# A change to a kernel

A Trainium2 kernel in raw Bass. Each change is traced through the code before it is run; then its result is given, and at the end why.

## The inputs

From the reference program:

~~~python
kernel_name = 'mk_adaln_attn_ffn_d1_seqx_r4_a67d91'
~~~

The reference program's inputs, by name, type and shape:

~~~text
x: float32 [32, 64, 256]
fside_Bx8_0: float32 [32, 8]
condB_sharedgateprob: float32 [32]
itok_B_0_2: int32 [32]
L0_cond_Wg: float32 [8, 256, 1024]
L0_cond_Wu: float32 [8, 256, 1024]
L0_cond_Wd: float32 [8, 1024, 256]
L0_cond_Sg: float32 [256, 1024]
L0_cond_Su: float32 [256, 1024]
L0_cond_Sd: float32 [1024, 256]
L0_attn_W_qkv: float32 [256, 768]
L0_attn_b_qkv: float32 [768]
L0_attn_W_out: float32 [256, 256]
L0_attn_b_out: float32 [256]
L0_attn_w_sur: float32 [256]
L0_attn_b_sur: float32 []
L0_attn_threshold: float32 []
L0_cond2_wi: float32 [5, 256, 1024]
L0_cond2_wo: float32 [5, 1024, 256]
L0_cond2_swi: float32 [2, 256, 1024]
L0_cond2_swo: float32 [2, 1024, 256]
L0_cond2_g1: float32 [768, 256]
L0_cond2_g2: float32 [256, 3]
L0_ffn_ln1_w: float32 [256]
L0_ffn_ln1_b: float32 [256]
L0_ffn_ln2_w: float32 [256]
L0_ffn_ln2_b: float32 [256]
L0_ffn_conv_w: float32 [256, 1, 3]
L0_ffn_attn_w: float32 [256, 768]
L0_ffn_proj_w: float32 [256, 256]
L0_ffn_router_w: float32 [256, 4]
L0_ffn_expert_wv: float32 [4, 256, 2048]
L0_ffn_expert_proj: float32 [4, 1024, 256]
~~~

## The kernel

This version passes the check below. Parts that the changes do not touch are left out, as marked.

~~~python
from contextlib import ExitStack
import numpy as np
import concourse.bass as bass
from concourse import mybir
F32 = mybir.dt.float32
F32R = mybir.dt.float32r
BF16 = mybir.dt.bfloat16
I32 = mybir.dt.int32
ALU = mybir.AluOpType
ACT = mybir.ActivationFunctionType
AX_X = mybir.AxisListType.X
P = 128
B, T, D = 32, 64, 256
N = B * T
KC = D // P
H, DH = 16, 16
F = 1024
FC = F // P
TW = 512
TT = N // TW
# ... lines 21 to 23 left out
E_COND, E_TYPE, E_SHARED, E_MOE = 8, 5, 2, 4
SLOT = 256
# ... lines 26 to 60 left out
def aligned(at):
    return (at + 31) // 32 * 32
# ... lines 63 to 71 left out
class ExpertStage:
    def __init__(self, nc, ctx, tag, ups):
        self.up = ctx.enter_context(nc.sbuf_tensor(f"{tag}_stage_up", [P, ups, KC, F], F32))
        self.down = ctx.enter_context(nc.sbuf_tensor(f"{tag}_stage_dn", [P, FC, D], F32))
        self.up_loaded = ctx.enter_context(nc.semaphore(f"{tag}_up_loaded"))
        self.dn_loaded = ctx.enter_context(nc.semaphore(f"{tag}_dn_loaded"))
        self.head_loaded = ctx.enter_context(nc.semaphore(f"{tag}_head_loaded"))
    def load_up(self, sp, sources):
        for j, src in enumerate(sources):
            sp.dma_start(self.up[:, j], src).then_inc(self.up_loaded, 16)
    def load_up_head(self, eng, sources):
        for j, src in enumerate(sources):
            eng.dma_start(self.up[:, j, :, 0:HEAD * P], src[:, :, 0:HEAD * P]).then_inc(self.head_loaded, 16)
    def load_up_rest(self, eng, sources):
        for j, src in enumerate(sources):
# ... lines 87 to 125 left out
class PairStage:
    HEAD = 2 * P
    def __init__(self, nc, ctx, room):
        self.up = nc.alloc_sbuf_tensor_at("cond_stage_up", [P, 2, KC, F], F32, offset=room)
        self.down = nc.alloc_sbuf_tensor_at("cond_stage_dn", [P, FC, D], F32, offset=room + 4 * 2 * KC * F)
        self.head_loaded, self.up_loaded, self.dn_loaded = (ctx.enter_context(nc.semaphore(f"pair_{n}"))
                                                            for n in ("head_loaded", "up_loaded", "dn_loaded"))
    def load_up(self, eng, sources):
        for u, src in enumerate(sources):
            eng.dma_start(self.up[:, u], src).then_inc(self.up_loaded, 16)
    def load_up_first(self, eng, sources):
        for u, src in enumerate(sources):
            eng.dma_start(self.up[:, u, :, 0:self.HEAD], src[:, :, 0:self.HEAD]).then_inc(self.head_loaded, 16)
        for u, src in enumerate(sources):
# ... lines 140 to 142 left out
def paired_experts(nc, m, x, saved, stage, experts, hyp):
    E, J, PAIRS = E_COND + 1, FC // 2, TT // 2
    CY = J * PAIRS
    UPS = 2
    A11, A12, A22, S2, S3, S4, S1 = range(7)
    B11, B21, B22, T1, T2, T3, T4 = range(7)
    sem = StageSemaphores(nc, "cond")
    ident_loaded, const_loaded, small_loaded = sem("ident_loaded"), sem("const_loaded"), sem("small_loaded")
    x_loaded = [sem(f"x_loaded{t}") for t in range(TT)]
    turned, raw_by_act, raw_by_dve = sem("x_turned"), sem("raw_by_act"), sem("raw_by_dve")
    spilled = [sem(f"spilled{p}") for p in range(PAIRS)]
    t_made, t_chain, x_rounded, x_lo_dve, x_lo_pool, zeroed = (
# ... lines 155 to 160 stand in the diff
    dn_done, gated, y_taken, gate_steps = sem("dn_done"), sem("gated"), sem("y_taken"), sem("gate_steps")
    rows = x.rearrange("b t d -> (b t) d").rearrange("(i p) d -> p i d", p=P)
    flat = m.sumT.rearrange("p c n -> p (c n)")
    x_tok = flat.rearrange("p (i d) -> p i d", d=D)
    raw = [flat[:, p * KC * 2 * TW:(p + 1) * KC * 2 * TW].rearrange("p (k n) -> p k n", k=KC) for p in range(PAIRS)]
# ... lines 166 to 168 left out
    with ExitStack() as s:
        sb = lambda name, shape, dt=F32: s.enter_context(nc.sbuf_tensor(f"cond_{name}", shape, dt))
        IN_X = KC * N // (2 * TW)
        xa = nc.alloc_sbuf_tensor_at("cond_x_hi_first", [P, IN_X, 2 * TW], F32R, offset=m.xT_at)
        xb = sb("x_hi", [P, 7 - IN_X, 2 * TW], F32R)
# ... lines 174 to 180 stand in the diff
        y_ps = [[m.bank[4], m.bank[5]], [m.bank[6], m.bank[7]]]
        LEFT, RIGHT = 0, 1
# ... lines 183 to 189 stand in the diff
        def raw_tasks(e, c, first, last, raws):
            if c == 0 and not first:
                raws(e, 3)
            elif c >= 5 and not last:
                raws(e + 1, c - 5)
        def sum_tasks(e, c, first, last, sums):
            if c < 2 and not first:
                sums(e, c + 2)
            elif c > 5 and not last:
# ... lines 199 to 204 left out
        with nc.Block() as block:
            @block.sync
            def _(sp):
# ... lines 208 to 213 left out
                for p in range(PAIRS):
                    sp.wait_ge(raw_by_act, 2 * (p + 1))
                    sp.wait_ge(raw_by_dve, 2 * (p + 1))
                    sp.dma_start(saved.rearrange("p (k n) -> p k n", k=KC)[:, :, both(p)], raw[p]).then_inc(spilled[p], 16)
                def load(e, of):
                    sp.wait_ge(up_ready, J * e)
                    stage.load_up(sp, (of[0], of[1]))
                    sp.wait_ge(dn_ready, J * e)
# ... lines 222 to 224 left out
                load(E - 1, experts(E - 1))
                sp.wait_ge(up_ready, J * E)
                sp.wait_ge(dn_ready, J * E)
                hyp.load(sp)
# ... lines 229 to 239 stand in the diff
                    if p == 0 and side == RIGHT and d == 0:
                        pe.wait_ge(dn_ready, J * e + j + 1)
                    if d == 0:
                        pe.wait_ge(h_ready, 4 * g + (2 if side == RIGHT else 4))
                    if j == 0 and not (isinstance(ph, int) and ph == 0):
                        pe.wait_ge(y_taken, 4 * (ph - 1) + (0 if side == RIGHT else 2) + d + 1)
                    for r in range(2):
                        tile = out[11 + 10 * r + side]
                        for k, (w, xs) in enumerate(((d_hi, h_hi), (d_hi, h_lo), (d_lo, h_hi))):
                            ins = pe.matmul(y_ps[side][d], w[:, 2 * j + r, d * P:(d + 1) * P], xs[:, tile],
                                            start=(j == 0 and r == 0 and k == 0), stop=(j == J - 1 and r == 1 and k == 2))
                    ins.then_inc(dn_done, 1)
                def turn(t, k):
                    for i in range(TW // P):
                        ins = pe.transpose(y_ps[t % 2][k][:, i * P:(i + 1) * P], x_tok[:, t * (TW // P) + i, k * P:(k + 1) * P], m.ident)
                    ins.then_inc(turned, 1)
# ... lines 256 to 317 stand in the diff
                        down(E - 1, CY - 1, side, d)
            @block.scalar
            def _(act):
                copy = lambda dst, src: act.activation(dst, src, ACT.Copy)
                def raws(e, j):
                    if isinstance(e, int) and e == 0:
                        if j < 2:
                            act.wait_ge(stage.up_loaded if j else stage.head_loaded, 16 * UPS)
                    else:
                        if j == 0:
                            act.wait_ge(stage.up_loaded, 16 * UPS * (e + 1))
                        act.wait_ge(p4_done, 2 * (CY * (e - 1) + J + j) + 2)
                    copy(w_hi[:, j, :, A11:A12 + 1], raw_up[:, :, :, upper(j)])
                    copy(w_hi[:, j, :, A22], raw_up[:, :, 1, lower(j)]).then_inc(w_rounded, 1)
                def sums(e, j):
                    act.wait_ge(w_summed, 4 * (J * e + j) + 4)
                    copy(w_hi[:, j, :, S2:S1 + 1].rearrange("p u (k s) n -> p u k (s n)", k=KC), raw_up[:, :, :, pair(j)]).then_inc(sums_rounded, 1)
                    round_down(e, j)
                def round_down(e, j):
                    if j == 0:
                        act.wait_ge(stage.dn_loaded, 16 * (e + 1))
                    if not (isinstance(e, int) and e == 0):
                        act.wait_ge(dn_done, 4 * (CY * (e - 1) + J + j) + 4)
                    copy(d_hi[:, 2 * j:2 * j + 2], raw_dn[:, 2 * j:2 * j + 2]).then_inc(dn_rounded, 1)
                def keep(e, c, u):
# ... lines 343 to 355 stand in the diff
                    act.wait_ge(ready, 2 * (CY * e + c) + 1)
                    act.activation(h[:, tile], src, ACT.Silu).then_inc(silu_done, 1)
                def round_hidden(e, c, which, n):
                    g = CY * e + c
                    tile = out[which]
                    act.wait_ge(h_made, 4 * g + tile + 1)
                    if not (isinstance(g, int) and g == 0):
                        act.wait_ge(dn_done, 4 * (g - 1) + (2 if which % 10 == 2 else 4))
                    copy(h_hi[:, tile], h[:, tile]).then_inc(h_rounded, 1)
                def round_x(p, i, n):
                    src = raw[p][:, i:i + n, sides[0]] if i < B22 else raw[p][:, 1:2, sides[1]] if i == B22 else t_room[p][:, i - T1:i - T1 + n]
# ... lines 367 to 391 stand in the diff
                            if c < J - 1:
                                sums(0, c + 1)
                            if c < J - 2:
                                raws(0, c + 2)
                            if c == 1:
                                act.wait_ge(raw_by_dve, 4)
                                round_x(1, B11, 2)
                                round_x(1, B22, 1)
                            if c == 2:
                                act.wait_ge(t_made, 8)
                                round_x(1, T1, 1)
                                round_x(1, T2, 2)
                                round_x(1, T4, 1)
                        sum_tasks(e, c, first, last, sums)
                        if last and c == 4:
# ... lines 407 to 431 stand in the diff
            @block.vector
            def _(dve):
                def keep_raw(p, t):
# ... lines 435 to 450 stand in the diff
                    dve.wait_ge(ready, 2 * g + 2)
                    dve.wait_ge(silu_done, 4 * g + tile + 1)
                    dve.tensor_tensor(h[:, tile], h[:, tile], src, ALU.mult).then_inc(h_made, 1)
                def split(e, c, which, n):
                    tile = out[which]
                    dve.wait_ge(h_rounded, 4 * (CY * e + c) + n)
                    dve.tensor_tensor(h_lo[:, tile], h[:, tile], h_hi[:, tile], ALU.subtract).then_inc(h_ready, 1)
                def take(e, p, side, first):
                    for d in range(KC):
# ... lines 460 to 462 left out
                        y, tok = y_ps[side][d], slice(t * TW, (t + 1) * TW)
# ... lines 464 to 469 left out
                        dve.tensor_tensor(m.sumT[:, d, tok], m.sumT[:, d, tok], y, ALU.add).then_inc(y_taken, 1)
                def gates():
# ... lines 472 to 476 left out
                                      m.not_shared[:].unsqueeze(1).to_broadcast([P, E_COND, B]), ALU.mult).then_inc(gate_steps, 1)
                    dve.tensor_scalar(m.neg_b_sur[:], m.b_sur[:], -1.0, None, ALU.mult)
                    dve.tensor_scalar(m.type_in[:], m.type_id[:], 0.0, float(E_TYPE - 1), ALU.max, ALU.min).then_inc(gate_steps, 1)
# ... lines 480 to 499 stand in the diff
                        if first and c == 1:
                            gates()
                        if first and c == J:
                            dve.wait_ge(zeroed, KC)
# ... lines 504 to 536 stand in the diff
                take(E - 1, 1, RIGHT, False)
# ... lines 538 to 548 stand in the diff
                    pool.wait_ge(w_summed, n + 2)
                    pool.tensor_tensor(at(0, upper), at(1, lower), at(0, upper), ALU.subtract).then_inc(w_summed, 1)
                    pool.wait_ge(w_summed, n + 3)
                    pool.tensor_tensor(at(1, upper), at(1, upper), at(0, upper), ALU.subtract).then_inc(w_summed, 1)
# ... lines 553 to 555 left out
                def split_sums(e, j):
                    pool.wait_ge(sums_rounded, J * e + j + 1)
                    pool.tensor_tensor(w_lo[:, j, :, S2:S1 + 1].rearrange("p u (k s) n -> p u k (s n)", k=KC), raw_up[:, :, :, pair(j)],
                                       w_hi[:, j, :, S2:S1 + 1].rearrange("p u (k s) n -> p u k (s n)", k=KC), ALU.subtract).then_inc(up_ready, 1)
                def split_down(e, j):
                    pool.wait_ge(dn_rounded, J * e + j + 1)
                    pool.tensor_tensor(d_lo[:, 2 * j:2 * j + 2], raw_dn[:, 2 * j:2 * j + 2], d_hi[:, 2 * j:2 * j + 2],
                                       ALU.subtract).then_inc(dn_ready, 1)
# ... lines 564 to 570 stand in the diff
                    pool.tensor_tensor(tm[:, 2], low[:, 1, sides[1]], low[:, 0, sides[1]], ALU.subtract).then_inc(t_made, 1)
                    pool.wait_ge(t_chain, 1)
                    pool.tensor_tensor(tm[:, 1], low[:, 1, sides[1]], tm[:, 0], ALU.subtract).then_inc(t_chain, 1)
# ... lines 574 to 586 stand in the diff
                t_right()
                raws(0, 2)
                split_sums(0, 2)
                split_down(0, 2)
                split_x(B11, 2, 2)
                split_x(B22, 1, 3)
                raws(0, 3)
                split_sums(0, 3)
                split_down(0, 3)
                split_x(T1, 1, 4)
                split_x(T2, 2, 6)
# ... lines 598 to 647 left out
def ffn(nc, m, tag, swiglu, groups, gate, targets, x_hi, x_lo, stage, beside):
    n = sum(g[0] for g in groups)
    ups = 2 if swiglu else 1
    sem = StageSemaphores(nc, tag)
# ... lines 652 to 656 left out
    h_rounded, h_ready = sem("h_rounded"), sem("h_ready")
    up_free = sem("up_free") if swiglu else h_ready
    gated, summed = sem("gated"), sem("summed")
    with ExitStack() as s:
        sb = lambda name, shape, dt=F32: s.enter_context(nc.sbuf_tensor(f"{tag}_{name}", shape, dt))
        w_hi = sb("w_hi", [P, ups, KC, F], F32R)
        w_lo = sb("w_lo", [P, ups, KC, F], F32R)
# ... lines 664 to 666 left out
        HB = 4
        h_hi = sb("h_hi", [P, HB, TW], F32R)
        h_lo = sb("h_lo", [P, HB, TW], F32R)
        if swiglu:
            silu, h = sb("silu", [P, 2, TW]), sb("h", [P, 2, TW])
# ... lines 672 to 674 left out
        y_ps = [[m.bank[4], m.bank[5]], [m.bank[6], m.bank[7]]]
        with nc.Block() as block:
            @block.sync
            def _(sp):
                beside.sync_early(sp)
                done = 0
# ... lines 681 to 720 left out
            def _(pe):
                def up_step(e, st):
# ... lines 723 to 726 left out
                    tok = slice(tt * TW, (tt + 1) * TW)
# ... lines 728 to 776 left out
            def _(act):
# ... lines 778 to 793 left out
                def round_hidden(e, st):
                    act.wait_ge(up_free, STEPS * e + st + 3)
                    act.activation(h_hi[:, st % HB], h[:, st % 2], ACT.Copy).then_inc(h_rounded, 1)
# ... lines 797 to 840 left out
            def _(dve):
# ... lines 842 to 857 left out
                def take(e, tt, target):
                    dve.wait_ge(dn_done, STEPS * e + FC * (tt + 1))
                    tok = slice(tt * TW, (tt + 1) * TW)
# ... lines 861 to 902 left out
                done = 0
# ... lines 904 to 917 left out
class AttentionWeights:
    def __init__(self, nc, m, ctx, raw, tag, w_qkv, w_out, b_qkv=None, b_out=None, w_sur=None, side=None):
        sb = lambda name, shape, dt=F32: ctx.enter_context(nc.sbuf_tensor(f"{tag}_{name}", shape, dt, side=side))
# ... lines 921 to 944 left out
        self.loaded, self.rounded, self.ready = (ctx.enter_context(nc.semaphore(f"{tag}_weights_{name}"))
# ... lines 946 to 958 left out
        for dst, src in self.loads:
# ... lines 960 to 962 left out
        sb = lambda name, shape: ctx.enter_context(nc.sbuf_tensor(f"router_{name}", shape, F32))
# ... lines 964 to 974 left out
        for dst, src in self.loads:
# ... lines 976 to 992 left out
    both = slice(n // 2 * 2 * P, (n // 2 + 1) * 2 * P)
    half = slice(n % 2 * T // 2, (n % 2 + 1) * T // 2)
    return xT[:, c, both].rearrange("p (s t) -> p s t", t=T)[:, :, half]
def hyper_units(nc, m, tag, resT, qk, v_blk, space, spike, wo, bo):
    QK, GH, HP, VW, S = 2 * D, H // 4, H // 2, DH + 1, T // 2
# ... lines 998 to 1006 left out
    last = max(lag.values())
    sem = StageSemaphores(nc, tag)
    stretched, turned, k_turned, q_taken, k_blocked = (
        sem(n) for n in ("stretched", "turned", "k_turned", "q_taken", "k_blocked"))
    scored, clamped, root_squared, root_logged, rooted = (
        sem(n) for n in ("scored", "clamped", "root_squared", "root_logged", "rooted"))
# ... lines 1013 to 1016 left out
    with ExitStack() as s2:
# ... lines 1018 to 1026 left out
        y_ps = m.bank[6][:, 0:H * VW]
# ... lines 1028 to 1041 left out
        with nc.Block() as block:
            @block.tensor
            def _(pe):
                def turn(i, q):
                    pe.wait_ge(stretched, i + 1)
                    chunk = lambda n: x[:, q, n * P:(n + 1) * P]
                    wait(pe, k_blocked, i)
                    for c in range(KC):
                        ins = pe.transpose(kT_ps[:, c * P:(c + 1) * P], chunk(KC + c), m.ident)
                    ins.then_inc(k_turned, 1)
                    wait(pe, q_taken, i)
                    for c in range(KC):
                        ins = pe.transpose(qT_ps[:, c * P:(c + 1) * P], chunk(c), m.ident)
                    ins.then_inc(turned, 1)
# ... lines 1056 to 1113 left out
            def _(act):
                copy = lambda dst, src: act.activation(dst, src, ACT.Copy)
# ... lines 1116 to 1201 left out
def attention(nc, m, tag, hyper, srcT, resT, w, router=None, stored=None):
    QK, GH = 2 * D, H // 4
    HP = H // 2
    VW = DH + 1
# ... lines 1206 to 1209 left out
    with ExitStack() as s:
        sb = lambda name, shape, dt=F32: s.enter_context(nc.sbuf_tensor(f"{tag}_{name}", shape, dt))
# ... lines 1212 to 1214 left out
        if hyper:
            bias, bo, ws = w.bias, w.bo, w.ws
            spike = sb("spike", [P, NP])
            space = sb("space", [P, NP, 2 * H])
        sem = StageSemaphores(nc, tag + "_in")
# ... lines 1220 to 1482 left out
        last = max(lag.values())
        sem = StageSemaphores(nc, tag)
        stretched, turned, k_turned, q_taken, k_blocked = (
# ... lines 1486 to 1498 left out
        with ExitStack() as s2:
# ... lines 1500 to 1512 left out
            y_ps = m.bank[6][:, 0:H * VW]
# ... lines 1514 to 1533 left out
            with nc.Block() as block:
# ... lines 1535 to 1557 left out
                def _(pe):
                    def turn(i, q, nth):
                        if hyper:
                            pe.wait_ge(stretched, i + 1)
                        else:
                            pe.wait_ge(brought[q], 16 * (nth + 1))
                        chunk = lambda n: x[:, q, n * P:(n + 1) * P]
                        wait(pe, k_blocked, i)
                        if not hyper:
                            wait(pe, kept, i + lag["turn"] - lag["route"])
                        for c in range(KC):
                            ins = pe.transpose(kT_ps[:, c * P:(c + 1) * P], chunk(KC + c), m.ident)
                        ins.then_inc(k_turned, 1)
                        wait(pe, q_taken, i)
                        if not hyper:
                            wait(pe, h_taken, i + lag["turn"] - lag["h_turn"] + 1)
                        for c in range(KC):
                            ins = pe.transpose(qT_ps[:, c * P:(c + 1) * P], chunk(c), m.ident)
                        ins.then_inc(turned, 1)
# ... lines 1577 to 1704 left out
                def _(dve):
# ... lines 1706 to 1763 left out
                    def keep(i, q, nth):
                        dve.wait_ge(routed, i + 1)
                        dve.tensor_copy(router.logits[:, bass.ds(i, 1)].rearrange("p o e -> p (o e)"), lg_ps).then_inc(kept, 1)
# ... lines 1767 to 1811 left out
        sb = lambda name, shape: ctx.enter_context(nc.sbuf_tensor(f"join_{name}", shape, F32, side="right"))
# ... lines 1813 to 1819 left out
        for dst, src in self.loads:
            sp.dma_start(dst[:], src, allow_slow_non_contiguous=True).then_inc(self.loaded, 16)
def join(nc, m, eo_rows, sent, sumT, s0, s1, gate, rope):
    sem = StageSemaphores(nc, "join")
# ... lines 1824 to 1827 left out
    turned, scaled, mix_steps, mixed = sem("turned"), sem("scaled"), sem("mix_steps"), sem("mixed")
# ... lines 1829 to 1835 left out
    with ExitStack() as s:
        sb = lambda name, shape: s.enter_context(nc.sbuf_tensor(f"join_{name}", shape, F32))
        y, first = sb("y", [P, NP, D]), sb("first", [B, D])
# ... lines 1839 to 1855 left out
        with nc.Block() as block:
# ... lines 1857 to 1871 left out
            def _(pe):
# ... lines 1873 to 1890 left out
                def turn(t):
                    pe.wait_ge(row_loaded[t], 16)
                    if t >= 2:
                        pe.wait_ge(scaled, t - 1)
                    for i in range(SUB):
                        for c in range(KC):
                            ins = pe.transpose(eo_ps[t % 2][:, c, i * P:(i + 1) * P], y[:, t * SUB + i, c * P:(c + 1) * P], m.ident)
                    ins.then_inc(turned, 1)
# ... lines 1899 to 2124 left out
        sb = lambda name, shape: ctx.enter_context(nc.sbuf_tensor(f"{tag}_{name}", shape, F32))
# ... lines 2126 to 2131 left out
        self.x_loaded, self.up_loaded, self.dn_loaded = pair("x_loaded"), pair("up_loaded"), pair("dn_loaded")
# ... lines 2133 to 2144 left out
        for j, src in enumerate(self.up_source(e)):
# ... lines 2146 to 2213 left out
def routed_ffn(nc, m, tag, swiglu, stage, prelude):
    ups = 2 if swiglu else 1
    n = SLOTS
    HALVES, LAG, UB, HB = SLOT // P, 3, 4, 4
    DN = LAG + 1
    sem = StageSemaphores(nc, tag)
    pair = lambda name: [sem(f"{name}{i}") for i in range(2)]
    x_loaded, up_loaded, dn_loaded, stored = stage.x_loaded, stage.up_loaded, stage.dn_loaded, stage.sent
    stage_up, stage_dn, x_row = stage.up, stage.down, stage.x_row
    x_turned, x_rounded, x_ready = sem("x_turned"), sem("x_rounded"), sem("x_ready")
# ... lines 2224 to 2226 left out
    h_made, h_rounded, h_ready = sem("h_made"), sem("h_rounded"), sem("h_ready")
    y_taken, kept = sem("y_taken"), sem("kept")
    dn_half_done = sem("dn_half_done")
    with ExitStack() as s_:
        sb = lambda name, shape, dt=F32: s_.enter_context(nc.sbuf_tensor(f"{tag}_{name}", shape, dt))
        w_hi, w_lo = sb("w_hi", [P, ups, KC, F], F32R), sb("w_lo", [P, ups, KC, F], F32R)
        d_hi, d_lo = sb("d_hi", [P, FC, D], F32R), sb("d_lo", [P, FC, D], F32R)
        x_hi, x_lo = sb("x_hi", [P, 2, KC, SLOT], F32R), sb("x_lo", [P, 2, KC, SLOT], F32R)
        h_hi, h_lo = sb("h_hi", [P, HB, SLOT], F32R), sb("h_lo", [P, HB, SLOT], F32R)
        y_row = sb("y_row", [P, 2, HALVES, D])
        carried, fence = stage.width > D, sb("fence", [P, 2, HALVES, 1])
        if carried:
            keep = sb("keep", [P, 2, HALVES, D])
        if swiglu:
            silu = sb("silu", [P, 2, SLOT])
        up_ps = [[m.bank[i][:, j * SLOT:(j + 1) * SLOT] for j in range(ups)] for i in range(UB)]
        y_ps = [m.bank[UB + q].rearrange("p (i d) -> p i d", d=D) for q in range(2)]
# ... lines 2244 to 2309 left out
                def turn(s, nth, q):
                    pe.wait_ge(x_loaded[q], 16 * HALVES * (nth + 1))
                    if not (isinstance(s, int) and s < 2):
                        pe.wait_ge(x_ready, s - 1)
                    for i in range(HALVES):
                        for c in range(KC):
                            ins = pe.transpose(x_ps[q][:, c, i * P:(i + 1) * P], x_row[:, q, i, fs(c)], m.ident)
                    ins.then_inc(x_turned, 1)
# ... lines 2318 to 2373 left out
                def round_x(s, q):
                    act.wait_ge(x_turned, s + 1)
                    act.activation(x_hi[:, q], x_ps[q], ACT.Copy).then_inc(x_rounded, 1)
# ... lines 2377 to 2384 left out
                def round_hidden(s, f):
                    act.wait_ge(h_made, FC * s + f + 1)
                    act.activation(h_hi[:, f % HB], up_ps[f % UB][1], ACT.Copy).then_inc(h_rounded, 1)
# ... lines 2388 to 2434 left out
                def split_x(s, q):
                    dve.wait_ge(x_rounded, s + 1)
                    dve.tensor_tensor(x_lo[:, q], x_ps[q], x_hi[:, q], ALU.subtract).then_inc(x_ready, 1)
# ... lines 2438 to 2504 left out
    sem = StageSemaphores(nc, tag)
    rounded, turned, taken = sem("rounded"), sem("turned"), sem("taken")
# ... lines 2507 to 2535 left out
def program(nc, a, out):
    with ExitStack() as ctx:
        m = Memory()
        sb = lambda name, shape, dt=F32: ctx.enter_context(nc.sbuf_tensor(name, shape, dt))
        ps = ctx.enter_context(nc.psum_tensor("ps", [P, 8, 512], F32))
        m.ps = ps
        m.bank = [ps[:, i, :] for i in range(8)]
# ... lines 2543 to 2599 left out
        with ExitStack() as s, ExitStack() as right:
            sb = lambda name, shape, dt=F32: s.enter_context(nc.sbuf_tensor(name, shape, dt))
            s0 = sb("s0", [P, KC, N])
            sent = [s.enter_context(nc.semaphore(f"typed_sent{i}")) for i in range(2)]
            second = s.enter_context(ExitStack())
            s1 = second.enter_context(nc.sbuf_tensor("s1", [P, KC, N], F32))
            with ExitStack() as f:
                slots = SlotStage(nc, f, m, "typed", 1, E_TYPE, lambda e: (up(wi)(e),), down(wo), typed_table, m.typed_rows[:], sent,
                                  f.enter_context(nc.semaphore("typed_stored")))
# ... lines 2609 to 2667 left out
~~~

## The check

Each version is built for the chip and then run in the instruction-level simulator with its race detector on. The run must end, and the outputs must be finite and agree with the reference within bounds. A version can fail by a data race, a semaphore race, a deadlock, NaN or inf, wrong values, a read of memory that it has not written, or a refusal by the build. The simulator fills memory that was never written with NaN and refuses most reads of bytes that still belong to an earlier tile. The race detector takes semaphore waits and drains, with what follows from them, as order. Queue order serves between TensorE's matmuls and transposes, except in the row-tile case below; on another engine it does not order a compute instruction's write after an earlier compute instruction's read, whatever the distance. It also counts as data races, when nothing orders them, two engines on one PSUM bank and 32-partition quadrant, reads included; two matmuls from different row tiles of one tiling mode into one bank and quadrant; and two Pool instructions in which different Q7 cores both read or both write the same 16 partitions, the cores being counted from each operand's start partition. A wait on an engine's compute instruction covers its earlier compute instructions. Most reads of SBUF or PSUM bytes last written under another tensor's name are refused, padding included.

## Change 1, to the kernel above

~~~diff
--- before.py
+++ after.py
@@ -155,6 +155,7 @@
         sem(n) for n in ("t_made", "t_chain", "x_rounded", "x_lo_dve", "x_lo_pool", "zeroed"))
     w_rounded, w_summed, sums_rounded, up_ready = sem("w_rounded"), sem("w_summed"), sem("sums_rounded"), sem("up_ready")
     dn_rounded, dn_ready = sem("dn_rounded"), sem("dn_ready")
+    plain_rounded, plain_ready = sem("plain_rounded"), sem("plain_ready")
     p1_done, p2_done, p3_done, p4_done, p5_done, p6_done, p7_done = (sem(f"p{i}_done") for i in range(1, 8))
     p1_kept, p5_kept, u2_made, u4_made, c22_made = (sem(n) for n in ("p1_kept", "p5_kept", "u2_made", "u4_made", "c22_made"))
     silu_done, h_made, h_rounded, h_ready = sem("silu_done"), sem("h_made"), sem("h_rounded"), sem("h_ready")
@@ -174,7 +175,9 @@
         x_lo = sb("x_lo", [P, 7, 2 * TW], F32R)
         w_hi, w_lo = sb("w_hi", [P, J, UPS, 7, P], F32R), sb("w_lo", [P, J, UPS, 7, P], F32R)
         d_hi, d_lo = sb("d_hi", [P, FC, D], F32R), sb("d_lo", [P, FC, D], F32R)
-        h_hi, h_lo = sb("h_hi", [P, 4, TW], F32R), sb("h_lo", [P, 4, TW], F32R)
+        h_hi = sb("h_hi", [P, 4, TW], F32R)
+        t_first = nc.alloc_sbuf_tensor_at("cond_t_first", [P, 4, TW], F32, offset=aligned(nc.sbuf_base))
+        h_lo = sb("h_lo", [P, 4, TW], F32R)
         h, p1_row, p5_row = sb("h", [P, 4, TW]), sb("p1_row", [P, TW]), sb("p5_row", [P, TW])
         x_hi = lambda i, n, c: xa[:, i:i + n, c] if i + n <= IN_X else xb[:, i - IN_X:i - IN_X + n, c]
         bank_a, bank_d, bank_b = m.bank[0], m.bank[2], [m.bank[1], m.bank[3]]
@@ -183,7 +186,7 @@
         cols = lambda p: slice(p * TW, (p + 1) * TW)
         both = lambda p: slice(p * 2 * TW, (p + 1) * 2 * TW)
         sides = (slice(0, TW), slice(TW, 2 * TW))
-        t_room = [h, flat[:, 0:4 * TW].rearrange("p (i n) -> p i n", i=4)]
+        t_room = [t_first, flat[:, 0:4 * TW].rearrange("p (i n) -> p i n", i=4)]
         pair = lambda j: slice(2 * j * P, (2 * j + 2) * P)
         upper, lower = (lambda j: slice(2 * j * P, (2 * j + 1) * P)), (lambda j: slice((2 * j + 1) * P, (2 * j + 2) * P))
         raw_up, raw_dn = stage.up, stage.down
@@ -229,11 +232,44 @@
                 sp.wait_ge(const_loaded, 16)
             @block.tensor
             def _(pe):
+                def multiply(bank, j, u, w, i, tok, opens):
+                    for k, (ws, xs) in enumerate(((w_hi, x_hi(i, 1, tok)), (w_hi, x_lo[:, i:i + 1, tok]), (w_lo, x_hi(i, 1, tok)))):
+                        ins = pe.matmul(bank, ws[:, j, u, w], xs.rearrange("p o n -> p (o n)"), start=(opens and k == 0), stop=(k == 2), skip_group_check=True)
+                    return ins
                 def product(bank, e, c, u, w, i, opens, done):
                     p, j = divmod(c, J)
-                    for k, (ws, xs) in enumerate(((w_hi, x_hi(i, 1, cols(p))), (w_hi, x_lo[:, i:i + 1, cols(p)]), (w_lo, x_hi(i, 1, cols(p))))):
-                        ins = pe.matmul(bank, ws[:, j, u, w], xs.rearrange("p o n -> p (o n)"), start=(opens and k == 0), stop=(k == 2), skip_group_check=True)
-                    ins.then_inc(done, 1)
+                    multiply(bank, j, u, w, i, cols(p), opens).then_inc(done, 1)
+                def plain_left(u):
+                    if u == 0:
+                        pe.wait_ge(plain_ready, 1)
+                        pe.wait_ge(x_lo_dve, 1)
+                    else:
+                        pe.wait_ge(silu_done, 1)
+                    multiply(bank_a, 0, u, A11, B11, cols(0), True).then_inc(p1_done, 1)
+                    if u == 0:
+                        pe.wait_ge(x_lo_dve, 2)
+                    multiply(bank_a, 0, u, A12, B21, cols(0), False).then_inc(p2_done, 1)
+                def plain_lower_left(u):
+                    if u == 0:
+                        pe.wait_ge(plain_ready, 3)
+                    else:
+                        pe.wait_ge(c22_made, 1)
+                    multiply(bank_b[u], J - 1, u, S1, B11, cols(0), True).then_inc(p6_done, 1)
+                    multiply(bank_b[u], 0, u, A22, B21, cols(0), False).then_inc(p4_done, 1)
+                def plain_right(u):
+                    if u == 0:
+                        pe.wait_ge(x_lo_dve, 3)
+                    else:
+                        pe.wait_ge(silu_done, 2)
+                    multiply(bank_d, 0, u, A11, T4, cols(1), True).then_inc(p5_done, 1)
+                    if u == 0:
+                        pe.wait_ge(x_lo_dve, 4)
+                    multiply(bank_d, 0, u, A12, B22, cols(0), False).then_inc(p3_done, 1)
+                def plain_lower_right(u):
+                    if u == 1:
+                        pe.wait_ge(silu_done, 4)
+                    multiply(bank_b[1 - u], J - 1, u, S1, T4, cols(1), True)
+                    multiply(bank_b[1 - u], 0, u, A22, B22, cols(0), False).then_inc(p7_done, 1)
                 def down(e, c, side, d):
                     p, j = divmod(c, J)
                     g, ph = CY * e + c, PAIRS * e + p
@@ -256,62 +292,67 @@
                 def quad(e, c, u, between):
                     p, j = divmod(c, J)
                     q, g = 2 * (CY * e + c) + u, CY * e + c
-                    start = isinstance(g, int) and g == 0
+                    early = isinstance(g, int) and g == 1 and u == 0
                     if p == 0 and u == 0:
                         pe.wait_ge(up_ready, J * e + j + 1)
-                    if start and u == 0:
-                        pe.wait_ge(x_lo_dve, 2)
                     if isinstance(g, int) and g == J and u == 0:
                         pe.wait_ge(x_lo_pool, 7)
                     if u == 1:
                         pe.wait_ge(silu_done, 4 * g + 1)
-                    elif not start:
+                    else:
                         pe.wait_ge(h_made, 4 * (g - 1) + 1)
                     product(bank_a, e, c, u, A11, B11, True, p1_done)
                     if u == 1:
                         pe.wait_ge(silu_done, 4 * g + 2)
-                    elif not start:
+                    else:
                         pe.wait_ge(h_made, 4 * (g - 1) + 2)
+                    if early:
+                        pe.wait_ge(x_lo_dve, 5)
                     product(bank_d, e, c, u, S1, T1, True, p5_done)
-                    if start and u == 0:
-                        pe.wait_ge(x_lo_dve, 3)
-                    if not start:
-                        pe.wait_ge(h_made if u == 1 else silu_done, 4 * g)
+                    pe.wait_ge(h_made if u == 1 else silu_done, 4 * g)
+                    if early:
+                        pe.wait_ge(x_lo_dve, 6)
                     product(bank_b[u], e, c, u, S2, T2, True, p6_done)
-                    pe.wait_ge(p1_kept, q + 1)
+                    pe.wait_ge(p1_kept, q - 1)
                     product(bank_a, e, c, u, A12, B21, False, p2_done)
                     between(0)
-                    if start and u == 0:
-                        pe.wait_ge(x_lo_dve, 6)
-                    pe.wait_ge(u4_made, q + 1)
+                    pe.wait_ge(u4_made, q - 1)
                     product(bank_d, e, c, u, S4, B22, False, p3_done)
+                    if early:
+                        pe.wait_ge(x_lo_dve, 8)
                     product(bank_b[u], e, c, u, S3, T3, False, p7_done)
                     between(1)
                     pe.wait_ge(c22_made, q + 1)
                     product(bank_b[u], e, c, u, A22, T4, False, p4_done)
-                def turn_right(n):
-                    if n == 0:
-                        pe.wait_ge(raw_by_act, 2)
-                        pe.wait_ge(raw_by_dve, 2)
-                    pe.wait_ge(x_loaded[2 + n], 16)
+                def turn_tile(t):
+                    pe.wait_ge(x_loaded[t], 16)
+                    if t >= 2:
+                        pe.wait_ge(raw_by_act, t - 1)
+                        pe.wait_ge(raw_by_dve, t - 1)
                     for k in range(KC):
-                        turn(2 + n, k)
+                        turn(t, k)
+                def plain():
+                    for u in range(UPS):
+                        plain_left(u)
+                        turn_tile(1 if u == 0 else 3)
+                        plain_lower_left(u)
+                        plain_right(u)
+                        if u == 0:
+                            turn_tile(2)
+                        plain_lower_right(u)
                 def expert(e, first, last):
                     for c in range(CY):
+                        if first and c == 0:
+                            plain()
+                            continue
                         for u in range(UPS):
-                            if first and c == 0:
-                                quad(e, c, u, turn_right if u == 0 else lambda n: None)
-                                continue
                             pe_e, pe_c = (e, c - 1) if c > 0 else (e - 1, CY - 1)
                             if first and c == 1 and u == 0:
                                 pe.wait_ge(raw_by_act, 4)
                                 pe.wait_ge(raw_by_dve, 4)
                             quad(e, c, u, lambda n: down(pe_e, pe_c, RIGHT if u == 0 else LEFT, n))
                 pe.wait_ge(ident_loaded, 16)
-                for t in range(2):
-                    pe.wait_ge(x_loaded[t], 16)
-                    for k in range(KC):
-                        turn(t, k)
+                turn_tile(0)
                 run(pe, expert)
                 for side in (RIGHT, LEFT):
                     for d in range(KC):
@@ -343,13 +384,13 @@
                     g = CY * e + c
                     q = 2 * g + u
                     act.wait_ge(p1_done, q + 1)
-                    if not (isinstance(q, int) and q == 0):
-                        act.wait_ge(u2_made, q)
+                    if not (isinstance(q, int) and q == 2):
+                        act.wait_ge(u2_made, q - 2)
                     copy(p1_row[:], bank_a).then_inc(p1_kept, 1)
                     act.wait_ge(p5_done, q + 1)
                     if u == 1:
                         act.wait_ge(silu_done, 4 * g + 3)
-                    elif not (isinstance(g, int) and g == 0):
+                    else:
                         act.wait_ge(h_made, 4 * (g - 1) + 3)
                     copy(p5_row[:], bank_d).then_inc(p5_kept, 1)
                 def silu(e, c, ready, src, tile):
@@ -367,25 +408,41 @@
                     copy(x_hi(i, n, cols(p)), src).then_inc(x_rounded, n)
                 def keep_raw(p, t):
                     copy(raw[p][:, 1, sides[t]], y_ps[t][1]).then_inc(raw_by_act, 1)
+                def plain():
+                    silu(0, 0, p2_done, bank_a, 0)
+                    act.wait_ge(t_made, 1)
+                    round_x(0, T1, 1)
+                    silu(0, 0, p3_done, bank_d, 1)
+                    act.wait_ge(t_made, 2)
+                    round_x(0, T2, 1)
+                    silu(0, 0, c22_made, p5_row[:], 2)
+                    silu(0, 0, p4_done, bank_b[0], 3)
+                    act.wait_ge(t_made, 4)
+                    round_x(0, T3, 1)
+                    round_x(0, T4, 1)
+                    act.wait_ge(turned, 2 * TT)
+                    for t in range(2):
+                        keep_raw(1, t)
+                def first_group(e, c, first, last):
+                    g = CY * e + c
+                    keep(e, c, 0)
+                    pe_e, pe_c = (e, c - 1) if c > 0 else (e - 1, CY - 1)
+                    round_hidden(pe_e, pe_c, 11, 3)
+                    round_hidden(pe_e, pe_c, 21, 4)
+                    act.wait_ge(h_ready, 4 * g)
+                    silu(e, c, p2_done, bank_a, 0)
+                    raw_tasks(e, c, first, last, raws)
+                    silu(e, c, p3_done, bank_d, 1)
+                    silu(e, c, c22_made, p5_row[:], 2)
+                    silu(e, c, p4_done, bank_b[0], 3)
                 def expert(e, first, last):
                     for c in range(CY):
                         g = CY * e + c
-                        keep(e, c, 0)
-                        if not (first and c == 0):
-                            pe_e, pe_c = (e, c - 1) if c > 0 else (e - 1, CY - 1)
-                            round_hidden(pe_e, pe_c, 11, 3)
-                            round_hidden(pe_e, pe_c, 21, 4)
-                            act.wait_ge(h_ready, 4 * g)
-                        silu(e, c, p2_done, bank_a, 0)
-                        raw_tasks(e, c, first, last, raws)
-                        silu(e, c, p3_done, bank_d, 1)
-                        silu(e, c, c22_made, p5_row[:], 2)
-                        silu(e, c, p4_done, bank_b[0], 3)
-                        keep(e, c, 1)
                         if first and c == 0:
-                            act.wait_ge(turned, 2 * TT)
-                            for t in range(2):
-                                keep_raw(1, t)
+                            plain()
+                        else:
+                            first_group(e, c, first, last)
+                            keep(e, c, 1)
                         if first and c < J:
                             if c == 0:
                                 round_down(0, 0)
@@ -407,25 +464,25 @@
                             hyp.round(act)
                         round_hidden(e, c, 12, 1)
                         round_hidden(e, c, 22, 2)
+                def raw_block(k, t):
+                    copy(x_hi(B11 + k, 1, cols(0)) if t == 0 else x_hi(B22, 1, cols(0)) if k else x_hi(T4, 1, cols(1)), y_ps[t][k]).then_inc(x_rounded, 1)
                 stage.load_up_first(act, experts(0)[0:2])
                 stage.load_down(act, experts(0)[2])
                 raws(0, 0)
-                act.wait_ge(turned, 2 * KC)
-                for t in range(2):
-                    keep_raw(0, t)
-                act.wait_ge(t_made, 1)
-                round_x(0, T1, 1)
-                act.wait_ge(raw_by_dve, 1)
-                round_x(0, B11, 2)
-                act.wait_ge(t_made, 2)
-                round_x(0, T2, 1)
+                copy(w_hi[:, J - 1, :, S1], raw_up[:, :, 0, lower(0)]).then_inc(plain_rounded, 1)
+                for k in range(KC):
+                    act.wait_ge(turned, k + 1)
+                    raw_block(k, 0)
+                raws(0, 1)
+                for k in range(KC):
+                    act.wait_ge(turned, KC + k + 1)
+                    raw_block(k, 1)
+                act.wait_ge(x_lo_dve, 2)
+                keep_raw(0, 0)
+                act.wait_ge(x_lo_dve, 4)
+                keep_raw(0, 1)
                 act.wait_ge(w_summed, 4)
                 copy(w_hi[:, 0, :, S2:S1 + 1].rearrange("p u (k s) n -> p u k (s n)", k=KC), raw_up[:, :, :, pair(0)]).then_inc(sums_rounded, 1)
-                round_x(0, B22, 1)
-                act.wait_ge(t_made, 4)
-                round_x(0, T3, 1)
-                round_x(0, T4, 1)
-                raws(0, 1)
                 run(act, expert)
                 round_hidden(E - 1, CY - 1, 11, 3)
                 round_hidden(E - 1, CY - 1, 21, 4)
@@ -435,16 +492,16 @@
                     dve.tensor_copy(raw[p][:, 0, sides[t]], y_ps[t][0]).then_inc(raw_by_dve, 1)
                 def combine(e, c, u):
                     q = 2 * (CY * e + c) + u
-                    dve.wait_ge(p1_kept, q + 1)
+                    dve.wait_ge(p1_kept, q - 1)
                     dve.wait_ge(p6_done, q + 1)
                     dve.tensor_tensor(bank_b[u], p1_row[:], bank_b[u], ALU.add).then_inc(u2_made, 1)
-                    dve.wait_ge(p5_kept, q + 1)
-                    dve.wait_ge(u2_made, q + 1)
+                    dve.wait_ge(p5_kept, q - 1)
+                    dve.wait_ge(u2_made, q - 1)
                     dve.tensor_tensor(bank_d, p5_row[:], bank_b[u], ALU.add).then_inc(u4_made, 1)
                 def lower_right(e, c, u):
                     q = 2 * (CY * e + c) + u
                     dve.wait_ge(p7_done, q + 1)
-                    dve.wait_ge(u4_made, q + 1)
+                    dve.wait_ge(u4_made, q - 1)
                     dve.tensor_tensor(p5_row[:], p5_row[:], bank_b[u], ALU.add).then_inc(c22_made, 1)
                 def hidden(e, c, ready, src, tile):
                     g = CY * e + c
@@ -480,20 +537,35 @@
                     dve.wait_ge(gate_steps, 3)
                     for e in range(E_TYPE):
                         dve.tensor_scalar(m.type_sel[:, :, e], m.type_in[:], float(e), None, ALU.is_equal)
-                def split_x(i, n, count):
-                    dve.wait_ge(x_rounded, count)
-                    src = raw[0][:, 0:2, sides[0]] if i == B11 else raw[0][:, 1:2, sides[1]] if i == B22 else t_room[0][:, i - T1:i - T1 + n]
-                    dve.tensor_tensor(x_lo[:, i:i + n, cols(0)], src, x_hi(i, n, cols(0)), ALU.subtract).then_inc(x_lo_dve, 1)
+                def split_block(k, t):
+                    n = KC * t + k
+                    hi, lo = ((x_hi(B11 + k, 1, cols(0)), x_lo[:, B11 + k, cols(0)]) if t == 0 else
+                              (x_hi(B22, 1, cols(0)), x_lo[:, B22, cols(0)]) if k else (x_hi(T4, 1, cols(1)), x_lo[:, T4, cols(1)]))
+                    dve.wait_ge(x_rounded, n + 1)
+                    dve.tensor_tensor(lo, y_ps[t][k], hi.rearrange("p o n -> p (o n)"), ALU.subtract).then_inc(x_lo_dve, 1)
+                def split_t(i):
+                    n = i - T1
+                    dve.wait_ge(x_rounded, 2 * KC + n + 1)
+                    dve.tensor_tensor(x_lo[:, i:i + 1, cols(0)], t_first[:, n:n + 1], x_hi(i, 1, cols(0)), ALU.subtract).then_inc(x_lo_dve, 1)
+                def plain_copy(u):
+                    dve.wait_ge(p7_done, u + 1)
+                    if u == 1:
+                        dve.wait_ge(silu_done, 3)
+                    dve.tensor_copy(p5_row[:], bank_b[1 - u]).then_inc(c22_made, 1)
                 def expert(e, first, last):
                     for c in range(CY):
                         p, j = divmod(c, J)
-                        combine(e, c, 0)
                         if not (first and c == 0):
+                            combine(e, c, 0)
                             pe_e, pe_c = (e, c - 1) if c > 0 else (e - 1, CY - 1)
                             split(pe_e, pe_c, 11, 3)
                             split(pe_e, pe_c, 21, 4)
-                        lower_right(e, c, 0)
-                        if first and c == 0:
+                            lower_right(e, c, 0)
+                        else:
+                            plain_copy(0)
+                            for i in (T1, T2, T3, T4):
+                                split_t(i)
+                            dve.wait_ge(x_lo_dve, 8)
                             dve.wait_ge(turned, 2 * TT)
                             for t in range(2):
                                 keep_raw(1, t)
@@ -504,33 +576,33 @@
                         if j < 2 and not (first and p == 0):
                             of_e, of_p = (e, 0) if p == 1 else (e - 1, 1)
                             take(of_e, of_p, RIGHT if j == 0 else LEFT, first)
-                        combine(e, c, 1)
+                        if not (first and c == 0):
+                            combine(e, c, 1)
                         hidden(e, c, p2_done, bank_a, 0)
                         hidden(e, c, p3_done, bank_d, 1)
-                        lower_right(e, c, 1)
+                        if first and c == 0:
+                            plain_copy(1)
+                        else:
+                            lower_right(e, c, 1)
                         dve.wait_ge(c22_made, 2 * (CY * e + c) + 2)
                         hidden(e, c, c22_made, p5_row[:], 2)
                         split(e, c, 12, 1)
                         split(e, c, 22, 2)
                         hidden(e, c, p4_done, bank_b[1], 3)
-                dve.wait_ge(turned, 2 * KC)
-                keep_raw(0, 0)
-                keep_raw(0, 1)
+                for t in range(2):
+                    for k in range(KC):
+                        split_block(k, t)
+                    dve.wait_ge(turned, KC * (t + 1))
+                    keep_raw(0, t)
                 dve.wait_ge(raw_by_act, 2)
                 dve.wait_ge(raw_by_dve, 2)
-                low, tm = raw[0], t_room[0]
+                low, tm = raw[0], t_first
                 dve.tensor_tensor(tm[:, 0], low[:, 0, sides[1]], low[:, 0, sides[0]], ALU.subtract).then_inc(t_made, 1)
                 dve.wait_ge(t_made, 1)
                 dve.tensor_tensor(tm[:, 1], low[:, 1, sides[1]], tm[:, 0], ALU.subtract).then_inc(t_made, 1)
-                split_x(T1, 1, 1)
-                split_x(B11, 2, 3)
-                split_x(T2, 1, 4)
                 dve.tensor_tensor(tm[:, 2], low[:, 1, sides[1]], low[:, 0, sides[1]], ALU.subtract).then_inc(t_made, 1)
                 dve.wait_ge(t_made, 2)
                 dve.tensor_tensor(tm[:, 3], low[:, 1, sides[0]], tm[:, 1], ALU.subtract).then_inc(t_made, 1)
-                split_x(B22, 1, 5)
-                split_x(T3, 1, 6)
-                split_x(T4, 1, 7)
                 run(dve, expert)
                 split(E - 1, CY - 1, 11, 3)
                 split(E - 1, CY - 1, 21, 4)
@@ -538,11 +610,17 @@
                 take(E - 1, 1, LEFT, False)
             @block.gpsimd
             def _(pool):
+                def split_upper(j):
+                    return pool.tensor_tensor(w_lo[:, j, :, A11:A12 + 1], raw_up[:, :, :, upper(j)], w_hi[:, j, :, A11:A12 + 1], ALU.subtract)
+                def split_lower(j):
+                    return pool.tensor_tensor(w_lo[:, j, :, A22], raw_up[:, :, 1, lower(j)], w_hi[:, j, :, A22], ALU.subtract)
                 def raws(e, j):
+                    pool.wait_ge(w_rounded, J * e + j + 1)
+                    split_upper(j)
+                    split_lower(j)
+                    sum_blocks(e, j)
+                def sum_blocks(e, j):
                     n = 4 * (J * e + j)
-                    pool.wait_ge(w_rounded, J * e + j + 1)
-                    pool.tensor_tensor(w_lo[:, j, :, A11:A12 + 1], raw_up[:, :, :, upper(j)], w_hi[:, j, :, A11:A12 + 1], ALU.subtract)
-                    pool.tensor_tensor(w_lo[:, j, :, A22], raw_up[:, :, 1, lower(j)], w_hi[:, j, :, A22], ALU.subtract)
                     at = lambda k, half: raw_up[:, :, k, half(j)]
                     pool.tensor_tensor(at(1, lower), at(0, lower), at(1, lower), ALU.add).then_inc(w_summed, 1)
                     pool.tensor_tensor(at(0, lower), at(0, upper), at(0, lower), ALU.subtract).then_inc(w_summed, 1)
@@ -564,7 +642,7 @@
                 def t_right():
                     low, tm = raw[1], t_room[1]
                     pool.wait_ge(spilled[0], 16)
-                    pool.wait_ge(x_lo_dve, 6)
+                    pool.wait_ge(x_lo_dve, 4)
                     pool.wait_ge(raw_by_act, 4)
                     pool.wait_ge(raw_by_dve, 4)
                     pool.tensor_tensor(tm[:, 0], low[:, 0, sides[1]], low[:, 0, sides[0]], ALU.subtract).then_inc(t_chain, 1)
@@ -574,13 +652,19 @@
                     pool.wait_ge(t_chain, 2)
                     pool.tensor_tensor(tm[:, 3], low[:, 1, sides[0]], tm[:, 1], ALU.subtract).then_inc(t_made, 3)
                 def split_x(i, n, count):
-                    pool.wait_ge(x_rounded, 7 + count)
+                    pool.wait_ge(x_rounded, 8 + count)
                     src = raw[1][:, 0:2, sides[0]] if i == B11 else raw[1][:, 1:2, sides[1]] if i == B22 else t_room[1][:, i - T1:i - T1 + n]
                     pool.tensor_tensor(x_lo[:, i:i + n, cols(1)], src, x_hi(i, n, cols(1)), ALU.subtract).then_inc(x_lo_pool, n)
                 pool.memset(m.minus_one[:], -1.0)
-                raws(0, 0)
+                pool.wait_ge(w_rounded, 1)
+                split_upper(0).then_inc(plain_ready, 1)
+                split_lower(0).then_inc(plain_ready, 1)
+                pool.wait_ge(plain_rounded, 1)
+                pool.tensor_tensor(w_lo[:, J - 1, :, S1], raw_up[:, :, 0, lower(0)], w_hi[:, J - 1, :, S1], ALU.subtract).then_inc(plain_ready, 1)
+                pool.wait_ge(plain_ready, 3)
+                sum_blocks(0, 0)
+                raws(0, 1)
                 split_sums(0, 0)
-                raws(0, 1)
                 split_sums(0, 1)
                 split_down(0, 0)
                 split_down(0, 1)
~~~

### Trace

**Step 1. Hunks in order.**
1. New semaphores `plain_rounded`, `plain_ready`.
2. `t_first` is placed at `aligned(nc.sbuf_base)`, before `h_lo` is allocated, so the two overlay each other. `t_room[0]` becomes `t_first` instead of `h`.
3. PE: group 0 becomes eight classical products per operand pair in `plain`. It uses `bank_a` = bank 0, `bank_d` = bank 2 and `bank_b` = banks 1 and 3, with temporaries `w[J-1, :, S1]` (A21) and the `T4`/`cols(1)` slot (B12).
4. PE `quad`: counts of `p1_kept` and `u4_made` drop by 2, `early` waits are added, and `turn_tile` replaces `turn_right`.
5. ACT: `keep` offsets, `plain`, `first_group`, `raw_block`; the prologue is reordered.
6. DVE: `combine`/`lower_right` offsets, `split_block`, `split_t`, `plain_copy`; the prologue is reordered.
7. Pool: `raws` is split up, `plain_ready` increments are added, `t_right` waits `x_lo_dve` 4, and `split_x` waits 8 + count.

**Step 2. Does the `t_first`/`h_lo` overlay break?** Both are 4·512·4 = 8192 bytes. DVE writes `t_first`; ACT reads it in `round_x(0, T1..T4)` and DVE reads it in `split_t`. The first `h_lo` write is `split(0,0,12,1)` on DVE. It waits `h_rounded` 1, which ACT posts after its `round_x` calls. DVE's own reads are covered by `dve.wait_ge(x_lo_dve, 8)`: four `split_block` plus four `split_t` make 8. No later reader of `t_first` appears.

**Step 3. Prologue, with numbers.** PE turns tile 0 into banks 4 and 5 (`turned` 1, 2). ACT `raw_block(0,0)` reads bank 4 and posts `x_rounded` 1; DVE `split_block(0,0)` waits for 1 before reading bank 4. Bank 5 follows the same pattern with 2. DVE `keep_raw(0,0)` reads bank 4. ACT's `keep_raw(0,0)` reads bank 5 only after `x_lo_dve` 2. Tile 1 repeats this in banks 6 and 7, with `x_lo_dve` 4.

Does `raw[0]` overwrite tokens not yet turned? ACT writes `flat` 1024..1535, which lies in tile 1, after having waited `turned` 4. DVE writes `flat` 0..511 in tile 0 after `turned` 2. Both are ordered.

`turn_tile(2)` waits `raw_by_act` 1 and `raw_by_dve` 1, which cover all reads of banks 4 and 5. `turn_tile(3)` waits for 2, covering banks 6 and 7.

**Step 4. Operand forms.** `raw_block` copies a `[P, 512]` source to a `[P, 1, 512]` destination, while `split_block` flattens its operand. Element counts agree; the Trainium skill does not say what the builder demands here. ACT and DVE may both read PSUM, and each DVE `tensor_tensor` in `split_block` has one PSUM input.

**Step 5. Weights.** Pool `split_upper` posts `plain_ready` 1, `split_lower` 2, and the A21 split 3 after `plain_rounded` 1. `sum_blocks(0,0)` rewrites `raw_up` only after `plain_ready` 3, so ACT's A21 copy and the Pool reads are finished. `w_hi[:, 3, :, S1]` is next written by `sums(0,3)` at c = 2, after ACT saw `p1_done` 3, hence after all of `plain`. `T4`/`cols(1)` is rewritten at c = 2 under the same order.

**Step 6. Values of group 0.** Bank 0 gets A11·B11 + A12·B21 = C11. Bank 2 gets A11·B12 + A12·B22 = C12. `bank_b[u]` gets A21·B11 + A22·B21 = C21. `bank_b[1-u]` gets A21·B12 + A22·B22 = C22, copied to `p5_row`. The tiles read afterwards (0, 1, 2, 3) agree with these.

**Step 7. Counters and deadlock.** `plain` leaves p1..p7 at 2 each and `c22_made` at 2. `p1_kept`, `u2_made`, `u4_made` and `p5_kept` start at 0, so q = 2 needs 1 = q − 1 and q = 3 needs `u2_made` 1 = q − 2. A later one, q = 10, needs 9, for `u4_made` posted by the ninth combine. `x_rounded` reaches 8 before pair 1, matching 8 + count. PE's `turn_tile(2)` needs `raw_by_act` 1, which ACT posts before its `plain`. No cycle appears.

**Step 8. Bank reuse inside `plain`.** For u = 1, bank 0 waits `silu_done` 1. Bank 3 waits `c22_made` 1, which is `plain_copy(0)` finished. Bank 2 waits `silu_done` 2, and bank 1 waits `silu_done` 4. All four are closed by those waits.

**Step 9. Bank reuse from `plain` into `quad(0, 1, 0)`.** `plain_lower_right(1)` fills `bank_b[0]` = bank 1 and posts `p7_done` 2. DVE then runs `hidden` on tile 0 (`h_made` 1), `hidden` on tile 1 (`h_made` 2), and only then `plain_copy(1)`: `dve.tensor_copy(p5_row[:], bank_b[1 - u])`, a read of bank 1 posting `c22_made` 2. The third `hidden` posts `h_made` 3.

What does PE wait for before `product(bank_b[u], e, c, u, S2, T2, True, p6_done)` with u = 0, again bank 1?
- `raw_by_act` 4 and `raw_by_dve` 4: DVE's `keep_raw` precedes `plain_copy(1)`.
- `up_ready` 2: Pool `split_sums(0,1)` follows ACT `sums(0,1)`, and neither waits for `c22_made` or a later `h_made`.
- `h_made` 1, then `h_made` 2: both posted by instructions before `plain_copy(1)`.
- `silu_done` 4·g = 4: posted by ACT in `plain` before bank 1 was refilled.
- `x_lo_dve` 5 and 6: posted by `split_t`, earlier still.

`p1_kept` 1, the calls to `down` and `c22_made` 3 all come after this product. Nothing therefore orders the DVE read of bank 1 before PE's opening write to it. In the old code bank 1 was last read for u = 0, by silu on tile 3, so `silu_done` 4 sufficed; the swapped bank `1 - u` breaks that assumption.

**Step 10. Is the neighbour bank safe?** Bank 3 at u = 1 waits `h_made` 4·1 = 4, the DVE `hidden` that reads `bank_b[1]`. It is ordered. `p5_row` is covered by `silu_done` 3 before `plain_copy(1)`, and by `h_made` 3 before the next `keep`.

**Step 11. Weighing.** Deadlock, values and memory reuse all come out clean. The open pair is DVE's `plain_copy(1)` reading bank 1 against TensorE's S2·T2 product writing the same bank and quadrants. The Trainium skill's PSUM page asks for semaphore guards by bank and quadrant, and no wait supplies one here. Because the detector goes by semaphore order, the missing edge should be reported whatever the timing. The forecast is a data race on bank 1 at the start of group 1; the `raw_block` shape is a small remaining doubt about the build.

Verdict before the run: it fails with a data race (chance of passing: 7 in 100).

### Result

The version failed with a data race.

~~~text
PsumBankConflict: PSUM bank conflict (core 0): PE WRITE(ps) and the earlier DVE READ(ps) both use PSUM bank 1, partitions 0-31, and nothing orders them: the earlier instruction is DVE instruction #20 and engine PE is only synchronized with DVE instructions through #19.
Prior Instruction I-3524 : DVE TensorCopy wait:S[cond_silu_done]>=3 out=[dt.float32@cond_p5_row_set:[[512, 128], [1, 512]]] in=[dt.float32@ps_set+512:[[4096, 128], [1, 512]]]  update:S[cond_c22_made]++1
Current Instruction I-233 :  PE Matmult wait:S[cond_x_lo_dve]>=6 out=[dt.float32@ps_set+512:[[4096, 128], [1, 512]]] in=[dt.float32r@cond_x_hi_set:[[3072, 128], [1, 512]], dt.float32r@cond_w_hi_set+2176:[[7168, 128], [1, 128]]] start_tensor_calc=True stop_tensor_calc=False tile_size=(128, 128) tile_position=(0, 0) 
~~~

## Trying a fix

Step 9 found this: the DVE TensorCopy, posting `cond_c22_made`, is `plain_copy(1)` reading bank 1; the PE Matmult waiting `x_lo_dve` 6 opens S2·T2. PE knows DVE through #19 only, so it needs `c22_made` 2, that copy's own increment.

~~~diff
--- before.py
+++ after.py
@@ -313,4 +313,5 @@
                     if early:
                         pe.wait_ge(x_lo_dve, 6)
+                        pe.wait_ge(c22_made, 2)
                     product(bank_b[u], e, c, u, S2, T2, True, p6_done)
                     pe.wait_ge(p1_kept, q - 1)
~~~

`c22_made` 2 is reached only when `plain_copy(1)` has finished, so the bank 1 read precedes the opening write. That copy needs `p7_done` 2 and `silu_done` 3, both due from `plain`, so no cycle arises; the third increment comes after this product. Other bank handovers recount cleanly. The remaining risk is a second fault hidden by the first, such as Pool's new order of `raws(0, 1)` before `split_sums(0, 0)`. Chance of passing: 85 in 100.

The patched version passed the check.

The run confirms that `c22_made` 2 orders the copy before S2·T2 and that neither a deadlock nor another fault that the check reports follows; the patched version was not run on a chip. The patch cures the fault with one wait and keeps the change whole. The other handover, bank 3 at u = 1, already waits `h_made` 4 and needs no mending.

## Why change 1 failed

The deciding rule, in the check's statement and on the PSUM page of the Trainium skill, is that two engines may not touch one bank and quadrant unordered. Before the change, bank 1's last reader in group 0 was `silu(e, c, p4_done, bank_b[0], 3)`, which `silu_done` 4 covered.

A run on a chip could go wrong too: overlap raises PSUM_COLLISION with wrong reads, and a late copy would take S2·T2 for C22. Whether the two overlap in time was not run.

The trace in hindsight. Step 9 decided it and holds: it names the bank, both instructions and the waits that PE passes, and the message agrees. The run of the patched version to its end settles the doubt of step 4 about the `[P, 1, 512]` destination in `raw_block`. Step 9 rests on printed lines except for the left-out `run`, which starts `expert` with the first expert, and there the message's wait for `x_lo_dve` 6 bears it out; the search for a deadlock in step 7 also leans on left-out ones, such as the loads that post `x_loaded`, and there the pass of the patched version is the evidence.

To carry over. When a change swaps which PSUM bank holds a result (`bank_b[1 - u]` for `bank_b[u]`), list the last reader of each bank and check that the next access by another engine waits, directly or through other waits, for that reader or for something ordered after it. A wait for an instruction before the reader does not cover it.
